# A change to a kernel

A Trainium2 kernel in raw Bass. Each change is traced through the code before it is run; then its result is given, and at the end why.

## The inputs

From the reference program:

~~~python
kernel_name = 'mk_adj_ffn_d1_adj_r2_70d53b'
~~~

The reference program's inputs, by name, type and shape:

~~~text
x: float32 [16, 512, 128]
adj: float32 [16, 512, 512]
L0_gnn_w_se: float32 [3, 128]
L0_gnn_b_se: float32 [3]
L0_gnn_conv1_w: float32 [128, 128, 1]
L0_gnn_bn1_g: float32 [128]
L0_gnn_bn1_b: float32 [128]
L0_gnn_bn1_m: float32 [128]
L0_gnn_bn1_v: float32 [128]
L0_gnn_conv2_w: float32 [128, 128, 17]
L0_gnn_bn2_g: float32 [128]
L0_gnn_bn2_b: float32 [128]
L0_gnn_bn2_m: float32 [128]
L0_gnn_bn2_v: float32 [128]
L0_gnn_w_msg: float32 [128, 128]
L0_gnn_b_msg: float32 [128]
L0_gnn_w_ih: float32 [384, 256]
L0_gnn_b_ih: float32 [384]
L0_gnn_w_hh: float32 [384, 128]
L0_gnn_b_hh: float32 [384]
L0_ffn_gamma: float32 [128]
L0_ffn_beta: float32 [128]
L0_ffn_Wr: float32 [128, 8]
L0_ffn_br: float32 [8]
L0_ffn_W1: float32 [8, 128, 256]
L0_ffn_b1: float32 [8, 256]
L0_ffn_W2: float32 [8, 256, 128]
L0_ffn_b2: float32 [8, 128]
~~~

## The kernel

This version passes the check below. Parts that the changes do not touch are left out, as marked.

~~~python
from contextlib import ExitStack
import numpy as np
import concourse.bass as bass
from concourse import mybir
F32 = mybir.dt.float32
F32R = mybir.dt.float32r
U32 = mybir.dt.uint32
I32 = mybir.dt.int32
ALU = mybir.AluOpType
ACT = mybir.ActivationFunctionType
AX = mybir.AxisListType
P = 128
GRAPHS = 16
NODES = 512
NT = NODES // P
TOKENS = GRAPHS * NODES
TAPS = 17
PAD = TAPS // 2
SPACE = 3
S_ROWS = [0, SPACE, 2 * SPACE, 3 * SPACE, 64, 64 + SPACE, 96, 96 + SPACE]
EXPERTS = 8
HALVES = 2
TOP = 2
EPS = 1e-5
TILE = 256
TT = TILE // P
SLOTS = 4
RING = 2 * SLOTS
TILES = TOKENS * TOP // TILE + EXPERTS - 1
LAST = TILES - (SLOTS * (GRAPHS - 1) - (EXPERTS - 1))
STREAMED = SLOTS * (GRAPHS - 1)
TAKEN = SLOTS * TILE
REGION = TOKENS + 4 * P
ROW = 144
R_W = P
R_ID = P + EXPERTS
DUMMY = EXPERTS * REGION
SE, CONV1, MSG = 0, 1, 2
CONV_A = 3
TAPS_A = (TAPS + 1) // 2
CONV_B = CONV_A + TAPS_A
TAPS_B = TAPS // 2
IH = CONV_B + TAPS_B
HH = IH + 6
CONV_S = HH + 3
SPLIT_BLOCKS = CONV_S + TAPS_B
W1 = HH + 3
W2 = W1 + 16
BLOCKS = W2 + 16
WCOLS = BLOCKS * P
HALF = NODES // 2
PADDED = NODES + 2 * PAD
(V_G1, V_G2, V_V1, V_V2, V_B1, V_B2, V_M1, V_M2, V_IH, V_HH, V_GAMMA, V_BETA, V_SE, V_EB1, V_BR, V_BM,
 V_WR, V_EB2) = (0, 1, 2, 3, 4, 5, 6, 7, 8, 11, 14, 15, 16, 17, 33, 33 + EXPERTS, 34 + EXPERTS, 34 + 2 * EXPERTS)
VCOLS = V_EB2 + EXPERTS
D_SC1, D_SC2, D_BI1, D_BI2, D_R, D_Z, D_P1, D_P2, D_N = range(9)
C_ID = 0
C_TRI = C_ID + P
C_DU = C_TRI + P
C_DV = C_DU + 1
C_IOTA = C_DV + 1
C_HALF = C_IOTA + EXPERTS + 1
C_BASE = C_HALF + 2 * NT
C_START = C_BASE + EXPERTS
C_TID = C_START + EXPERTS
C_STEP = C_TID + NT
C_TRI8 = C_STEP + LAST
C_OH = C_TRI8 + EXPERTS * EXPERTS
CCOLS = C_OH + EXPERTS * EXPERTS
# ... lines 70 to 72 left out
X_OH = X_B2 + 1
XCOLS = 272
ROUTER_GAP = 3
ROUTER_PRE = 12
ROUTER_STEPS = 20
TAB_STEPS = 16
LAST_STEPS = 15
# ... lines 80 to 98 left out
def pad_rows():
    r = np.zeros((SLOTS, TILE, ROW), np.float32)
    r[:, :, R_ID] = (TOKENS + np.arange(TILE)).astype(np.uint32).view(np.float32)
    return r.reshape(SLOTS * TILE, ROW)
def gnn_moe(nc, x, adj_t, weights, vectors, consts, pads, routed, w1_all, w2_all, out):
    x_v = x.rearrange("g (t p) d -> g p t d", p=P)
    adj_v = adj_t.rearrange("g (t p) n -> g p t n", p=P)
    out_v = out[0:TOKENS, :].rearrange("(g t p) d -> g p t d", p=P, t=NT)
    with ExitStack() as ctx:
        def sb(name, shape, dt=F32):
            return ctx.enter_context(nc.sbuf_tensor(name, shape, dt))
        def bank(name):
            return ctx.enter_context(nc.psum_tensor(name, [P, 512], F32))
        def sem(name):
            return ctx.enter_context(nc.semaphore(name))
        with ExitStack() as early:
            def once(name, shape, dt=F32):
                return early.enter_context(nc.sbuf_tensor(name, shape, dt))
# ... lines 117 to 124 left out
        w2_t = [sb(f"w2_t{i}", [P, XCOLS]) for i in range(RING)]
        yT = [sb(f"yT{i}", [P, TILE]) for i in range(2)]
        y_t = [sb(f"y_t{i}", [P, TT, P]) for i in range(RING)]
        xT_h = [sb(f"xT_h{i}", [P, TILE], F32R) for i in range(2)]
        xT_l = [sb(f"xT_l{i}", [P, TILE], F32R) for i in range(2)]
        ge = [sb(f"ge{i}", [P, HALVES, TILE]) for i in range(2)]
        pick_w = [sb(f"pick_w{i}", [P, TT, EXPERTS]) for i in range(2)]
        own_w = [sb(f"own_w{i}", [P, TT]) for i in range(2)]
# ... lines 133 to 142 left out
        x_ln = sb("x_ln", [P, NT, P])
        x_res = sb("x_res", [P, NT, P])
        adj = sb("adj", [P, NT, NODES])
        st = sb("st", [P, 2, NT, 6])
# ... lines 147 to 190 left out
        at_f = sb("at_f", [P, NT, 2])
        at_u = sb("at_u", [P, NT * 2], U32)
        t_c = sb("t_c", [1, EXPERTS], I32)
        t_q = sb("t_q", [1, EXPERTS], I32)
        t_a = sb("t_a", [1, EXPERTS])
        t_d = sb("t_d", [1, EXPERTS])
        t_tri = sb("t_tri", [1, EXPERTS, EXPERTS])
        t_cum = sb("t_cum", [1, EXPERTS])
        t_z = sb("t_z", [1, EXPERTS + 1])
        t_le = sb("t_le", [1, LAST, EXPERTS])
        t_e = sb("t_e", [1, LAST])
        t_oh = sb("t_oh", [1, LAST, EXPERTS + 1])
        t_s = sb("t_s", [1, LAST])
        t_mc = sb("t_mc", [1, EXPERTS + 1])
        t_tk = sb("t_tk", [1, EXPERTS])
        t_start = sb("t_start", [1, LAST], I32)
        t_expert = sb("t_expert", [1, LAST], I32)
        t_pad = sb("t_pad", [1, EXPERTS], I32)
        parts = {
            "first": (SE, 3, w_raw[:, (TAPS + TAPS_B) * P:(TAPS + TAPS_B + 3) * P]),
            "conv_s": (CONV_S, TAPS_B, w_raw[:, TAPS * P:(TAPS + TAPS_B) * P]),
            "conv_a": (CONV_A, TAPS_A, w_raw[:, 0:TAPS_A * P]),
            "conv_b": (CONV_B, TAPS_B, w_raw[:, TAPS_A * P:TAPS * P]),
            "gates": (IH, 9, gates_raw[:]),
        }
        G0, G1, G2, H0, H1, Y, C2, M = (bank(n) for n in ("G0", "G1", "G2", "H0", "H1", "Y", "C2", "M"))
        DIST = (G2, G1, G0, M)
        LOGITS, RANKS, COUNTS = C2[:, 0:32], C2[:, 32:64], C2[:, 64:64 + EXPERTS]
        XT, HID, YO = (H1, G2), (H0, G0), (Y, G1)
        w_loaded, w_hi_done, w_lo_done = (
            {name: sem(f"{what}_{name}") for name in parts} for what in ("w_loaded", "w_hi", "w_lo"))
        vec_loaded, cst_loaded = sem("vec_loaded"), sem("cst_loaded")
# ... lines 223 to 228 left out
        pads_stored = sem("pads_stored")
        x_ln_loaded, x_res_loaded, adj_loaded, out_set, rows_out = map(
            sem, ("x_ln_loaded", "x_res_loaded", "adj_loaded", "out_set", "rows_out"))
        pe_xnT, pe_xT, pe_conv1, pe_s, pe_msg, pe_router, pe_dist, pe_rank, pe_conv2, pe_msgT = map(
            sem, ("pe_xnT", "pe_xT", "pe_conv1", "pe_s", "pe_msg", "pe_router", "pe_dist", "pe_rank",
# ... lines 234 to 246 left out
        nmp_split, gate_step, gru_step, xc_base = map(sem, ("nmp_split", "gate_step", "gru_step", "xc_base"))
        tab_step = sem("tab_step")
        xt_in = [sem(f"xt_in{i}") for i in range(RING)]
        w1_in = [sem(f"w1_in{i}") for i in range(RING)]
# ... lines 251 to 254 left out
        def hi(block, width=P):
            return w_hi[:, block * P:block * P + width]
        def lo(block, width=P):
            return w_lo[:, block * P:block * P + width]
        def is_graph(g, n):
            return isinstance(g, int) and g == n
        def flat(tile):
            return tile[:, :, :].rearrange("p t d -> p (t d)")
        def tile_of(at, j):
            g, pair, odd = at
            if j == SLOTS:
                return SLOTS * (g - 2), SLOTS * odd, 16 * pair
            return SLOTS * (g - 3) + j, SLOTS * (1 - odd) + j, 16 * (pair if odd else pair - 1)
        def last_tiles():
            for n in range(STREAMED - SLOTS, STREAMED + LAST):
                yield n, n % RING, 16 * (n // RING + 1), n % 2
        def run(engine, iteration):
            for g in range(4):
                iteration((g, g // 2, g % 2), gnn=True, tail=g > 0, more=True, moe=g > 2)
            with engine.Fori(2, GRAPHS // 2 - 1) as pair:
                for odd in range(2):
                    iteration((2 * pair + odd, pair, odd), gnn=True, tail=True, more=True, moe=True)
            for g in range(GRAPHS - 2, GRAPHS + 1):
                iteration((g, g // 2, g % 2), gnn=g < GRAPHS, tail=True, more=g < GRAPHS - 1, moe=True)
        block = ctx.enter_context(nc.Block())
        @block.sync
        def _(sp):
            def load(name):
                first, blocks, raw = parts[name]
                sp.dma_start(raw, weights[:, first * P:(first + blocks) * P]).then_inc(w_loaded[name], 16)
            sp.dma_start(x_ln[:], x_v[0]).then_inc(x_ln_loaded, 16)
            sp.dma_start(vec[:], vectors).then_inc(vec_loaded, 16)
            sp.dma_start(cst[:], consts).then_inc(cst_loaded, 16)
            for name in ("first", "conv_a", "conv_b"):
                load(name)
            sp.dma_start(adj[:], adj_v[0]).then_inc(adj_loaded, 16)
            load("gates")
            sp.dma_start(w1_raw[:], weights[:, W1 * P:(W1 + 16) * P]).then_inc(w1_loaded, 16)
            sp.dma_start(w2_s[:, :, 0:2 * P],
                         weights[:, W2 * P:(W2 + 16) * P].rearrange("p (e h) -> p e h", e=EXPERTS)).then_inc(w2_loaded, 16)
            sp.dma_start(routed[DUMMY:DUMMY + SLOTS * TILE, :], pads).then_inc(pads_stored, 16)
            sp.dma_start(out[TOKENS:TOKENS + TILE, :], pads[0:TILE, 0:P]).then_inc(out_set, 16)
            def tile_loads(j, at, e):
                sp.dma_start(xt[j][:], routed[bass.ds(at, TILE), :].rearrange("(t p) c -> p t c", p=P)).then_inc(
                    xt_in[j], 16)
                sp.dma_start(w1_t[j][:].bitcast(F32), w1_all[bass.ds(e, 1), :, :].rearrange("e p h -> p (e h)")).then_inc(
                    w1_in[j], 16)
                sp.dma_start(w2_t[j][:], w2_all[bass.ds(e, 1), :, :].rearrange("e p h -> p (e h)")).then_inc(w2_in[j], 16)
            def choice(i):
                at = sp.value_load(t_start[0:1, i:i + 1], min_val=0, max_val=DUMMY + (SLOTS - 1) * TILE)
                e = sp.value_load(t_expert[0:1, i:i + 1], min_val=0, max_val=EXPERTS - 1)
                return at, e
            def iteration(at, gnn, tail, more, moe):
                g, pair, odd = at
                d = g - 1
                def slot(j):
                    if moe and not is_graph(g, 3):
                        sp.wait_ge(added, 16 * TT * (SLOTS * (g - 4) + j + 1))
                    tile_loads(SLOTS * odd + j, *chosen[j])
                if is_graph(g, 1):
                    sp.wait_ge(w12_ready, 2)
                    sp.dma_start(w1_all.rearrange("e p h -> p e h"), w1_s[:].bitcast(F32)).then_inc(w12_stored, 16)
                    sp.dma_start(w2_all.rearrange("e p h -> p e h"), w2_s[:]).then_inc(w12_stored, 16)
                if tail:
                    sp.wait_ge(x1_ready, d + 1)
                    sp.dma_start(out_v[d], x1[:]).then_inc(out_set, 16)
                if gnn:
                    if moe or is_graph(g, 2):
                        sp.wait_ge(tab_step, TAB_STEPS * (g - 1))
                    sp.dma_start(x_res[:], x_v[g]).then_inc(x_res_loaded, 16)
                if more:
                    sp.wait_ge(a_prod, NT * g + NT)
                    sp.dma_start(adj[:], adj_v[g + 1]).then_inc(adj_loaded, 16)
                if more and not is_graph(g, GRAPHS - 2):
                    sp.wait_ge(xl_ready, g + 2)
                    sp.dma_start(x_ln[:], x_v[g + 2]).then_inc(x_ln_loaded, 16)
                if is_graph(g, 2):
                    sp.wait_ge(w12_stored, 32)
                    sp.wait_ge(pads_stored, 16)
                if moe or is_graph(g, 2):
                    if is_graph(g, GRAPHS):
                        sp.wait_ge(tab_step, TAB_STEPS * (g - 1))
                    chosen = [choice(j) for j in range(SLOTS)]
                    sp.wait_ge(rows_out, 16 * NT * TOP * (g - 1))
                    for j in range(SLOTS):
                        slot(j)
            sp.wait_ge(xl_ready, 1)
            sp.dma_start(x_ln[:], x_v[1]).then_inc(x_ln_loaded, 16)
            run(sp, iteration)
            sp.wait_ge(tab_step, TAB_STEPS * (GRAPHS - 1) + LAST_STEPS)
            for e in range(EXPERTS):
                at = sp.value_load(t_pad[0:1, e:e + 1], min_val=e * REGION, max_val=e * REGION + TOKENS)
                sp.dma_start(routed[bass.ds(at, TILE), :], pads[0:TILE, :]).then_inc(pads_stored, 16)
            sp.wait_ge(rows_out, 16 * NT * TOP * GRAPHS)
            sp.wait_ge(pads_stored, 16 * (EXPERTS + 1))
            for i in range(LAST):
                n = STREAMED + i
                at, e = choice(i)
                sp.wait_ge(added, 16 * TT * (n - RING + 1))
                tile_loads(n % RING, at, e)
            sp.wait_ge(added, 16 * TT * (STREAMED + LAST))
        @block.tensor
        def _(pe):
            ident = cst[:, C_ID:C_ID + P]
            def product(psum, w, rhs_h, rhs_l, start=True, stop=True):
                pe.matmul(psum, hi(w), rhs_h, start=start, stop=False)
                pe.matmul(psum, hi(w), rhs_l, start=False, stop=False)
                return pe.matmul(psum, lo(w), rhs_h, start=False, stop=stop)
            def transposes(psum, tile):
                for t in range(NT):
                    last = pe.transpose(psum[:, t * P:(t + 1) * P], tile[:, t * P:(t + 1) * P], ident)
                return last
            def row_transposes(psum, tile, blocks):
                for t in range(blocks):
                    last = pe.transpose(psum[:, t * P:(t + 1) * P], tile[:, t, 0:P], ident)
                return last
            def conv_sum(a, b):
                for i in range(a, b):
                    w = CONV_S + i if i < TAPS_B else CONV_A + i
                    last = product(C2[:, 0:HALF], w, cv_h[:, 2, i:i + HALF], cv_l[:, 2, i:i + HALF],
                                   start=(i == 0), stop=(i == TAPS_A - 1))
                if b == TAPS_A:
                    last.then_inc(pe_conv_s, 1)
            def conv_diff(a, b):
                for k in range(a, b):
                    h, i = divmod(k, TAPS_A)
                    last = product(C2[:, h * HALF:(h + 1) * HALF], CONV_A + k, cv_h[:, h, i:i + HALF],
                                   cv_l[:, h, i:i + HALF], start=(i == 0), stop=(k in (TAPS_A - 1, TAPS - 1)))
                if b == TAPS:
                    last.then_inc(pe_conv2, 1)
            def dist(j):
                pe.matmul(DIST[j][:], u_s[:, j * P:(j + 1) * P], v_s[:], start=True, stop=True).then_inc(pe_dist, 1)
            def turn(n, j, loads, s=0, free=1):
                pe.wait_ge(xt_in[j], loads)
                if not is_graph(n, 0):
                    pe.wait_ge(xT_split, n + 1 - free)
                row_transposes(XT[s], xt[j], TT).then_inc(pe_xtT, 1)
            def hidden(n, j, loads, s=0, free=1):
                w, x_h, x_l = w1_t[j], xT_h[j % 2], xT_l[j % 2]
                pe.wait_ge(xT_split, n + 1)
                pe.wait_ge(w1_in[j], loads)
                if not is_graph(n, 0):
                    pe.wait_ge(gelu_done, n + 1 - free)
                for h in range(HALVES):
                    psum = HID[s][:, h * TILE:(h + 1) * TILE]
                    pe.matmul(psum, w[:, h * P:(h + 1) * P], x_h[:], start=True, stop=False)
                    pe.matmul(psum, w[:, h * P:(h + 1) * P], x_l[:], start=False, stop=False)
                    last = pe.matmul(psum, w[:, (2 + h) * P:(3 + h) * P], x_h[:], start=False, stop=True)
                last.then_inc(pe_h, 1)
            def second(n, j, s=0, free=1):
                pe.wait_ge(gelu_done, n + 1)
                if not is_graph(n, 0):
                    pe.wait_ge(y_done, n + 1 - free)
                for h in range(HALVES):
                    last = pe.matmul(YO[s][:, 0:TILE], w2_t[j][:, h * P:(h + 1) * P], ge[j % 2][:, h, :],
                                     start=(h == 0), stop=(h == HALVES - 1))
                last.then_inc(pe_y, 1)
            def back(n, j, s=0):
                pe.wait_ge(yT_done, n + 1)
                for t in range(TT):
                    last = pe.transpose(YO[s][:, TILE + t * P:TILE + (t + 1) * P], yT[j % 2][:, t * P:(t + 1) * P], ident)
                last.then_inc(pe_yT, 1)
            def first(g):
                pe.wait_ge(xlT_split, g + 1)
                if not is_graph(g, 0):
                    pe.wait_ge(nmp_split, g)
                product(G0[:], CONV1, xlT_h[:], xlT_l[:]).then_inc(pe_conv1, 1)
            def head(g):
                if not is_graph(g, 0):
                    pe.wait_ge(r_tanh, g)
                product(G2[:], SE, xlT_h[:], xlT_l[:]).then_inc(pe_s, 1)
                if not is_graph(g, 0):
                    pe.wait_ge(z_tanh, g)
                product(G1[:], MSG, xlT_h[:], xlT_l[:]).then_inc(pe_msg, 1)
            def iteration(at, gnn, tail, more, moe):
                g, pair, odd = at
                d = g - 1
                def tile_a(j):
                    if moe:
                        hidden(*tile_of(at, j))
                    if moe or (is_graph(g, 2) and j == SLOTS - 1):
                        turn(*tile_of(at, j + 1))
                    if moe and not is_graph(tile_of(at, j)[0], 0):
                        n = tile_of(at, j)[0] - 1
                        back(n, (tile_of(at, j)[1] - 1) % RING)
                def tile_b(j):
                    if moe:
                        second(*tile_of(at, j)[0:2])
# ... lines 443 to 532 left out
                if gnn:
                    pe.wait_ge(nmp_split, g + 1)
                    product(G2[:], IH + 3, nm_h, nm_l, start=False).then_inc(pe_r, 1)
                    product(G1[:], IH + 4, nm_h, nm_l, start=False).then_inc(pe_z, 1)
                if more:
                    first(g + 1)
                tile_a(3)
                if gnn:
                    if tail:
                        pe.wait_ge(tab_step, TAB_STEPS * d + 1)
                    product(C2[:], IH + 2, xc_h[:], xc_l[:], stop=False)
                    product(C2[:], IH + 5, nm_h, nm_l, start=False).then_inc(pe_n, 1)
                if more:
                    head(g + 1)
# ... lines 547 to 572 left out
        def _(act):
            def w_hi_part(name):
                first, blocks, raw = parts[name]
                if name == "conv_s":
                    act.wait_ge(conv_summed, 1)
                else:
                    act.wait_ge(w_loaded[name], 16)
                nc.scalar.copy(w_hi[:, first * P:(first + blocks) * P], raw).then_inc(w_hi_done[name], 1)
            def turned(n, j, s=0):
                act.wait_ge(pe_xtT, n + 1)
                if not isinstance(n, int) or n >= 2:
                    act.wait_ge(pe_h, n - 1)
                nc.scalar.copy(xT_h[j % 2][:], XT[s][:, 0:TILE]).then_inc(xT_hi, 1)
            def gelu(n, j, loads, s=0):
                act.wait_ge(w2_in[j], loads)
                act.wait_ge(pe_h, n + 1)
                if not isinstance(n, int) or n >= 2:
                    act.wait_ge(pe_y, n - 1)
                for h in range(HALVES):
                    last = nc.scalar.activation(ge[j % 2][:, h, :], HID[s][:, h * TILE:(h + 1) * TILE], ACT.Gelu,
                                                bias=w2_t[j][:, X_B1 + h:X_B1 + h + 1])
                last.then_inc(gelu_done, 1)
            def results(n, j, s=0):
                act.wait_ge(pe_y, n + 1)
                if not isinstance(n, int) or n >= 2:
                    act.wait_ge(pe_yT, n - 1)
                nc.scalar.activation(yT[j % 2][:], YO[s][:, 0:TILE], ACT.Identity,
                                     bias=w2_t[j][:, X_B2:X_B2 + 1]).then_inc(yT_done, 1)
            def turned_hi(graph):
                act.wait_ge(pe_xT, graph + 1)
                nc.scalar.copy(xlT_h[:], M[:]).then_inc(xlT_hi, 1)
            def first(g):
                act.wait_ge(pe_conv1, g + 1)
                if not is_graph(g, 0):
                    act.wait_ge(diff_split, g)
                nc.scalar.activation(h1[:, PAD:PAD + NODES], G0[:], ACT.Relu, scale=dv[:, D_SC1:D_SC1 + 1],
                                     bias=dv[:, D_BI1:D_BI1 + 1]).then_inc(h1_f32, 1)
            def iteration(at, gnn, tail, more, moe):
                g, pair, odd = at
                d = g - 1
                def tile_turned(j):
                    if moe or (is_graph(g, 2) and j == SLOTS):
                        turned(*tile_of(at, j)[0:2])
                def tile_gelu(j):
                    if moe:
                        gelu(*tile_of(at, j))
                def tile_results(j):
                    if moe and not is_graph(tile_of(at, 0)[0] + j, -1):
                        results(tile_of(at, 0)[0] + j, (tile_of(at, 0)[1] + j) % RING)
# ... lines 622 to 726 left out
        def _(pool):
            def w_lo_part(name):
                first, blocks, raw = parts[name]
                cols = slice(first * P, (first + blocks) * P)
                pool.wait_ge(w_hi_done[name], 1)
                nc.gpsimd.tensor_tensor(w_lo[:, cols], raw, w_hi[:, cols].bitcast(F32),
                                        ALU.subtract).then_inc(w_lo_done[name], 1)
            def after_waits(i):
                nc.gpsimd.tensor_tensor(pool_spare[:, i:i + 1], cst[:, 0:1], cst[:, 1:2], ALU.add)
            def add(n, j):
                pool.wait_ge(y_done, n + 1)
                if not is_graph(n, 0):
                    pool.wait_ge(added, 16 * TT * n)
                if not isinstance(n, int):
                    after_waits(j)
                for t in range(TT):
                    nc.gpsimd.indirect_dma_start(
                        out=out, out_offset=bass.IndirectOffsetOnAxis(
                            ap=xt[j][:, t, R_ID:R_ID + 1].bitcast(U32), axis=0),
                        in_=y_t[j][:, t, :], in_offset=None, compute_op=ALU.add).then_inc(added, 16)
            def powers(a, b):
                nc.gpsimd.tensor_tensor(rs[:, a:b], ve[:, a:b], cst[:, C_HALF:C_HALF + b - a], ALU.pow).then_inc(rstd, 1)
            def iteration(at, gnn, tail, more, moe):
                g, pair, odd = at
                d = g - 1
                def tile_add(j):
                    if moe and not is_graph(tile_of(at, 0)[0] + j, -1):
                        add(tile_of(at, 0)[0] + j, (tile_of(at, 0)[1] + j) % RING)
                if more:
                    pool.wait_ge(ln1_step, 3 * g + 6)
                if tail:
                    pool.wait_ge(ln2_step, 3 * d + 3)
                powers(0 if tail else NT, 2 * NT if more else NT)
                if moe:
                    pool.wait_ge(out_set, 16 * (g - 1))
                tile_add(-1)
                if gnn:
                    pool.wait_ge(both_f32, g + 1)
                    pool.wait_ge(xlT_f32, g + 1)
                    if tail:
                        pool.wait_ge(gru_step, 3 * d + 3)
                    pairs = "p (m h) -> p m h"
                    nc.gpsimd.tensor_tensor(xc[:].rearrange(pairs, h=2), xlT[:].rearrange(pairs, h=2),
                                            both.unsqueeze(2).broadcast_to([P, HALF, 2]),
                                            ALU.add).then_inc(xc_base, 1)
                tile_add(0)
                tile_add(1)
                if tail:
                    pool.wait_ge(rt_step, ROUTER_STEPS * d + ROUTER_STEPS)
                    if not isinstance(g, int):
                        after_waits(RING)
                    for t in range(NT):
                        for k in range(TOP):
                            n = t * TOP + k
                            nc.gpsimd.indirect_dma_start(
                                out=routed, out_offset=bass.IndirectOffsetOnAxis(ap=at_u[:, n:n + 1], axis=0),
                                in_=row[:, t, :], in_offset=None).then_inc(rows_out, 16)
                tile_add(2)
            nc.gpsimd.memset(row[:], 0.0).then_inc(zeroed, 1)
# ... lines 786 to 800 left out
            add(STREAMED - SLOTS - 1, (STREAMED - SLOTS - 1) % RING)
            pool.wait_ge(out_set, 16 * (GRAPHS + 1))
            for n, j, loads, s in last_tiles():
                add(n, j)
        @block.vector
        def _(dve):
            def w_lo_part(name):
                first, blocks, raw = parts[name]
                cols = slice(first * P, (first + blocks) * P)
                dve.wait_ge(w_hi_done[name], 1)
                nc.vector.tensor_tensor(w_lo[:, cols], raw, w_hi[:, cols].bitcast(F32),
                                        ALU.subtract).then_inc(w_lo_done[name], 1)
            def split(src, dst_h, dst_l, hi_done, lo_done, g):
                nc.vector.tensor_copy(dst_h, src).then_inc(hi_done, 1)
                dve.wait_ge(hi_done, g + 1)
                nc.vector.tensor_tensor(dst_l, src, dst_h.bitcast(F32), ALU.subtract).then_inc(lo_done, 1)
            def stack(tile, src, pattern, a=0, b=P):
                return nc.vector.scalar_tensor_tensor(out=tile[a:b, :], in0=tile[a:b, :].bitcast(F32),
                                                      scalar=cst[a:b, pattern:pattern + 1], in1=src[a:b, :],
                                                      op0=ALU.mult, op1=ALU.add)
            def over(ap, axis, shape):
                return ap.unsqueeze(axis).broadcast_to(shape)
            def carry_wait():
                nc.vector.memset(spare[:], 0.0)
            def statistics(src, which, step, g, scale, bias):
                for t in range(NT):
                    last = nc.vector.bn_stats(st[:, which, t, :], src[:, t, :])
                last.then_inc(step, 1)
                dve.wait_ge(step, 3 * g + 1)
                carry_wait()
                for t in range(NT):
                    last = nc.vector.bn_aggr(mv[:, which, t, :], st[:, which, t, :])
                last.then_inc(step, 1)
                dve.wait_ge(step, 3 * g + 2)
                nc.vector.tensor_scalar(ve[:, which * NT:(which + 1) * NT], mv[:, which, :, 1], scale, bias, ALU.mult,
                                        ALU.add).then_inc(step, 1)
            def statistics_x(graph):
                dve.wait_ge(x_ln_loaded, 16 * graph + 16)
                statistics(x_ln, 1, ln1_step, graph, 1.0, EPS)
            def normalize_x(graph):
                dve.wait_ge(rstd, graph + 1)
                for t in range(NT):
                    last = nc.vector.tensor_scalar(xl[:, t, :], x_ln[:, t, :], mv[:, 1, t, 0:1],
                                                   rs[:, NT + t:NT + t + 1], ALU.subtract, ALU.mult)
                last.then_inc(xl_ready, 1)
            def split_lo(graph):
                dve.wait_ge(xlT_hi, graph + 1)
                nc.vector.tensor_tensor(xlT_l[:], M[:], xlT_h[:].bitcast(F32), ALU.subtract).then_inc(xlT_split, 1)
            def router_steps(d):
                done = [0]
                def step(instruction, wait=True):
                    done[0] += 1
                    instruction.then_inc(rt_step, 1)
                    if wait:
                        dve.wait_ge(rt_step, ROUTER_STEPS * d + done[0])
                def choose():
                    dve.wait_ge(pe_router, d + 1)
                    step(nc.vector.tensor_tensor(lg[:], LOGITS.rearrange("p (t e) -> p t e", t=NT),
                                                 over(br_b[:], 1, [P, NT, EXPERTS]), ALU.add))
                    carry_wait()
                    for t in range(NT):
                        last = nc.vector.max(top[:, t, :], lg[:, t, :])
                    step(last)
                    step(nc.vector.tensor_tensor(gap[:], top[:, :, 0], top[:, :, 1], ALU.subtract), wait=False)
                    assert done[0] == ROUTER_GAP
                    for t in range(NT):
                        last = nc.vector.max_index(top_i[:, t, :], top[:, t, :], lg[:, t, :])
                    step(last)
                    step(nc.vector.tensor_copy(pick[:], top_i[:, :, 0:2]))
                    hots = hot[:, :, :, :].rearrange("p t k e -> p (t k) e")
                    picks = pick[:, :, :].rearrange("p t k -> p (t k)")
                    step(nc.vector.tensor_tensor(hots, over(cst[:, C_IOTA:C_IOTA + EXPERTS], 1, [P, NT * 2, EXPERTS]),
                                                 over(picks, 2, [P, NT * 2, EXPERTS]), ALU.is_equal))
                    step(nc.vector.tensor_copy(pre[:, 0, :], pre[:, NT, :].bitcast(F32)), wait=False)
                    step(nc.vector.tensor_tensor(sel[:], hot[:, :, 0, :], hot[:, :, 1, :], ALU.add))
                    for t in range(NT):
                        step(nc.vector.tensor_tensor(pre[:, t + 1, :], pre[:, t, :].bitcast(F32),
                                                     sel[:, t, :].bitcast(F32), ALU.add), wait=(t < NT - 1))
                    assert done[0] == ROUTER_PRE
                def place():
                    hots = hot[:, :, :, :].rearrange("p t k e -> p (t k) e")
                    step(nc.vector.tensor_scalar(tid[:], tid[:], float(NODES), None, ALU.add), wait=False)
                    dve.wait_ge(gap_tanh, d + 1)
                    nc.vector.tensor_scalar(w12[:, :, 0], gap_t[:], 0.5, 0.5, ALU.mult, ALU.add)
                    step(nc.vector.tensor_scalar(w12[:, :, 1], gap_t[:], -0.5, 0.5, ALU.mult, ALU.add))
                    w12s = w12[:, :, :].rearrange("p t k -> p (t k)")
                    step(nc.vector.tensor_tensor(hot_w[:, :, :, :].rearrange("p t k e -> p (t k) e"), hots,
                                                 over(w12s, 2, [P, NT * 2, EXPERTS]), ALU.mult))
                    step(nc.vector.tensor_tensor(row[:, :, R_W:R_W + EXPERTS], hot_w[:, :, 0, :], hot_w[:, :, 1, :],
                                                 ALU.add))
                    step(nc.vector.tensor_copy(row[:, :, R_ID].bitcast(U32), tid[:]), wait=False)
                    dve.wait_ge(pe_rank, d + 1)
                    step(nc.vector.tensor_tensor(hot_w[:], hot[:], over(RANKS.rearrange("p (t e) -> p t e", t=NT), 2,
                                                                        [P, NT, 2, EXPERTS]), ALU.mult))
                    step(nc.vector.tensor_reduce(at_f[:].rearrange("p t k -> p (t k)"),
                                                 hot_w[:, :, :, :].rearrange("p t k e -> p (t k) e"), AX.X, ALU.add))
                    step(nc.vector.tensor_copy(at_u[:], at_f[:].rearrange("p t k -> p (t k)")), wait=False)
                    assert done[0] == ROUTER_STEPS
                return choose, place
            def table_steps(d, tiles):
                first = TAB_STEPS * d
                done = [0]
                every = tiles == LAST
                def step(instruction, wait=True):
                    done[0] += 1
                    instruction.then_inc(tab_step, 1)
                    if wait:
                        dve.wait_ge(tab_step, first + done[0])
                def count():
                    step(nc.vector.tensor_scalar(t_c[:], COUNTS[0:1, :], float(TILE - 1) if every else 0.0, None,
                                                 ALU.add), wait=False)
                def tables():
                    dve.wait_ge(tab_step, first + 1)
                    s_e = [1, tiles, EXPERTS]
                    s_e1 = [1, tiles, EXPERTS + 1]
                    steps = cst[0:1, C_STEP:C_STEP + tiles]
                    oh, ends = t_oh[:, 0:tiles, :], t_le[:, 0:tiles, :]
                    if every:
                        step(nc.vector.tensor_scalar(t_pad[:], t_c[:], -float(TILE - 1), None, ALU.add), wait=False)
                    step(nc.vector.tensor_scalar(t_q[:], t_c[:], -TILE, None, ALU.bitwise_and))
                    step(nc.vector.tensor_tensor(t_a[:], t_q[:], t_d[:], ALU.subtract))
                    step(nc.vector.tensor_tensor(t_tri[:], cst[0:1, C_TRI8:C_TRI8 + 64].rearrange(
                        "p (e f) -> p e f", f=EXPERTS), over(t_a[:], 1, [1, EXPERTS, EXPERTS]), ALU.mult))
                    step(nc.vector.tensor_reduce(t_cum[:], t_tri[:], AX.X, ALU.add))
                    step(nc.vector.tensor_tensor(t_z[:, 0:EXPERTS], t_q[:], t_cum[:], ALU.subtract), wait=False)
                    step(nc.vector.tensor_tensor(ends, over(t_cum[:], 1, s_e), over(steps, 2, s_e), ALU.is_le))
                    step(nc.vector.tensor_reduce(t_e[:, 0:tiles], ends, AX.X, ALU.add))
                    step(nc.vector.tensor_scalar(t_expert[:, 0:tiles], t_e[:, 0:tiles], float(EXPERTS - 1), None,
                                                 ALU.min), wait=False)
                    step(nc.vector.tensor_tensor(oh, over(cst[0:1, C_IOTA:C_IOTA + EXPERTS + 1], 1, s_e1),
                                                 over(t_e[:, 0:tiles], 2, s_e1), ALU.is_equal))
                    step(nc.vector.tensor_tensor(oh, oh, over(t_z[:], 1, s_e1), ALU.mult))
                    step(nc.vector.tensor_reduce(t_s[:, 0:tiles], oh, AX.X, ALU.add))
                    if every:
                        step(nc.vector.tensor_tensor(t_s[:, 0:tiles], t_s[:, 0:tiles], steps, ALU.add))
                        step(nc.vector.tensor_scalar(t_start[:, 0:tiles], t_s[:, 0:tiles], float(DUMMY), None, ALU.min),
                             wait=False)
                        assert done[0] == LAST_STEPS
                        return
                    step(nc.vector.tensor_tensor(t_start[:, 0:tiles], t_s[:, 0:tiles], steps, ALU.add), wait=False)
                    step(nc.vector.tensor_scalar(t_mc[:, 1:], t_cum[:], float(TAKEN), None, ALU.min))
                    step(nc.vector.tensor_tensor(t_tk[:], t_mc[:, 1:], t_mc[:, 0:EXPERTS], ALU.subtract))
                    step(nc.vector.tensor_tensor(t_d[:], t_d[:], t_tk[:], ALU.add), wait=False)
                    assert done[0] == TAB_STEPS
                return count, tables
            def operands_lo(g):
                dve.wait_ge(uv_hi, g + 1)
                stack(u_s, s_f, C_DU, 0, 96)
                stack(v_s, s_f, C_DV, 0, 64)
                stack(v_s, s_f, C_DV, 96, P).then_inc(uv_split, 1)
            def tile_lo(n, j, s=0):
                dve.wait_ge(xT_hi, n + 1)
                nc.vector.tensor_tensor(xT_l[j % 2][:], XT[s][:, 0:TILE], xT_h[j % 2][:].bitcast(F32),
                                        ALU.subtract).then_inc(xT_split, 1)
            def own_weight(n, j, loads):
                dve.wait_ge(w2_in[j], loads)
                dve.wait_ge(xt_in[j], loads)
                nc.vector.tensor_tensor(pick_w[j % 2][:], xt[j][:, :, R_W:R_W + EXPERTS],
                                        over(w2_t[j][:, X_OH:X_OH + EXPERTS], 1, [P, TT, EXPERTS]),
                                        ALU.mult).then_inc(own_step, 1)
                dve.wait_ge(own_step, n + 1)
                nc.vector.tensor_reduce(own_w[j % 2][:], pick_w[j % 2][:], AX.X, ALU.add).then_inc(own_done, 1)
            def weigh(n, j, s=0):
                dve.wait_ge(pe_yT, n + 1)
                dve.wait_ge(own_done, n + 1)
                nc.vector.tensor_tensor(y_t[j][:], YO[s][:, TILE:2 * TILE].rearrange("p (t d) -> p t d", t=TT),
                                        over(own_w[j % 2][:], 2, [P, TT, P]), ALU.mult).then_inc(y_done, 1)
            def first(g):
                dve.wait_ge(h1_f32, g + 1)
                split(h1[:, 1:PADDED:2], cv_h[:, 2, :], cv_l[:, 2, :], odd_hi, odd_split, g)
            def differences(g):
                nc.vector.tensor_tensor(diff[:, 0, :], h1[:, 0:PADDED:2], h1[:, 1:PADDED:2], ALU.subtract)
                nc.vector.tensor_tensor(diff[:, 1, :], h1[:, 2:PADDED + 2:2], h1[:, 1:PADDED:2],
                                    ALU.subtract).then_inc(diff_f32, 1)
                dve.wait_ge(diff_f32, g + 1)
                split(diff[:], cv_h[:, 0:2, :], cv_l[:, 0:2, :], diff_hi, diff_split, g)
            def iteration(at, gnn, tail, more, moe):
                g, pair, odd = at
                d = g - 1
                if tail:
                    choose, place = router_steps(d)
                    count, tables = table_steps(d, LAST if is_graph(d, GRAPHS - 1) else SLOTS)
                if is_graph(g, 1):
                    dve.wait_ge(w1_hi, 1)
                    nc.vector.scalar_tensor_tensor(
                        out=w1_s[:, :, 2 * P:4 * P], in0=w1_raw[:].rearrange("p (e h) -> p e h", e=EXPERTS),
                        scalar=vec[:, V_GAMMA:V_GAMMA + 1], in1=w1_s[:, :, 0:2 * P].bitcast(F32), op0=ALU.mult,
                        op1=ALU.subtract).then_inc(w12_ready, 1)
                    dve.wait_ge(w2_loaded, 16)
                    dve.wait_ge(pe_b1, 1)
                    nc.vector.tensor_tensor(w2_s[:, :, X_B1:X_B1 + HALVES],
                                            H0[:, 0:16].rearrange("p (e h) -> p e h", h=HALVES),
                                            vec[:, V_EB1:V_EB1 + 16].rearrange("p (e h) -> p e h", h=HALVES),
                                            ALU.add).then_inc(b1_set, 1)
                    nc.vector.tensor_copy(w2_s[:, :, X_B2], vec[:, V_EB2:V_EB2 + EXPERTS])
                    nc.vector.tensor_copy(w2_s[:, :, X_OH:X_OH + EXPERTS],
                                          cst[:, C_OH:C_OH + 64].rearrange("p (e f) -> p e f", f=EXPERTS))
                    nc.vector.memset(w2_s[:, :, X_OH + EXPERTS:], 0.0).then_inc(w12_ready, 1)
                def tile_split(j):
                    if moe or (is_graph(g, 2) and j == SLOTS):
                        tile_lo(*tile_of(at, j)[0:2])
                def tile_own(j):
                    if moe:
                        own_weight(*tile_of(at, j))
                def tile_weigh(j):
                    if moe and not is_graph(tile_of(at, 0)[0] + j, -1):
                        weigh(tile_of(at, 0)[0] + j, (tile_of(at, 0)[1] + j) % RING)
                tile_split(1)
                if gnn:
                    operands_lo(g)
                if tail:
                    dve.wait_ge(pe_outT, d + 1)
                    dve.wait_ge(x_res_loaded, 16 * d + 16)
                    dve.wait_ge(out_set, 16 * d + 16)
                    if not is_graph(d, 0):
                        dve.wait_ge(xn_ready, d)
                    nc.vector.scalar_tensor_tensor(out=flat(x1), in0=G0[:], scalar=0.5, in1=flat(x_res), op0=ALU.mult,
                                                   op1=ALU.add).then_inc(x1_ready, 1)
                    dve.wait_ge(x1_ready, d + 1)
                    statistics(x1, 0, ln2_step, d, 1.0 + EPS, EPS * EPS)
                tile_own(0)
                if tail:
                    dve.wait_ge(rstd, g + 2)
                    nc.vector.scalar_tensor_tensor(out=nb[:], in0=mv[:, 0, :, 0], scalar=-1.0, in1=rs[:, 0:NT],
                                                   op0=ALU.mult, op1=ALU.mult).then_inc(nb_done, 1)
                if more:
                    normalize_x(g + 1)
                if gnn:
                    dve.wait_ge(adj_loaded, 16 * g + 16)
                    for j in range(NT):
                        dve.wait_ge(exp_done, NT * g + j + 1)
                        nc.vector.tensor_tensor(ex[:, j, :], ex[:, j, :], adj[:, j, :], ALU.mult).then_inc(a_prod, 1)
                tile_weigh(0)
                tile_split(2)
                tile_own(1)
                if gnn:
                    dve.wait_ge(pe_conv2, g + 1)
                    dve.wait_ge(xc_base, g + 1)
                    pairs = xc[:].rearrange("p (m h) -> p m h", h=2)
                    nc.vector.scalar_tensor_tensor(out=pairs, in0=C2[:].rearrange("p (h m) -> p m h", h=2),
                                                   scalar=dv[:, D_SC2:D_SC2 + 1], in1=pairs, op0=ALU.mult,
                                                   op1=ALU.add).then_inc(xc_pre, 1)
                if more:
                    split_lo(g + 1)
                if gnn:
                    dve.wait_ge(xc_hi, g + 1)
                    nc.vector.scalar_tensor_tensor(out=xc_l[:], in0=xc[:], scalar=0.0, in1=xc_h[:].bitcast(F32),
                                                   op0=ALU.max, op1=ALU.subtract).then_inc(xc_split, 1)
                if tail:
                    choose()
                tile_weigh(1)
                if more and not is_graph(g, GRAPHS - 2):
                    statistics_x(g + 2)
                if gnn:
# ... lines 1055 to 1058 left out
                if tail:
                    place()
                    count()
                if gnn:
                    dve.wait_ge(r_tanh, g + 1)
# ... lines 1064 to 1073 left out
                    nc.vector.tensor_tensor(tr[:], tr[:], C2[:], ALU.add).then_inc(gate_step, 1)
                tile_split(4)
                tile_weigh(2)
                tile_own(3)
                if gnn:
                    dve.wait_ge(n_tanh, g + 1)
                    nc.vector.scalar_tensor_tensor(out=tz[:], in0=tz[:], scalar=-1.0, in1=nn[:], op0=ALU.add,
                                                   op1=ALU.mult).then_inc(gru_step, 1)
                    dve.wait_ge(gru_step, 3 * g + 2)
                    nc.vector.tensor_tensor(gr[:], gr[:], tz[:], ALU.subtract).then_inc(gru_step, 1)
                if more:
                    first(g + 1)
                tile_weigh(3)
                if more:
                    differences(g + 1)
                if tail:
                    tables()
            nc.vector.memset(u_s[96:P, :].bitcast(F32), -0.5)
            nc.vector.memset(v_s[64:96, :].bitcast(F32), -0.5).then_inc(rows_set, 1)
            nc.vector.memset(ones_r[:].bitcast(F32), 1.0)
            nc.vector.memset(t_mc[:], 0.0)
            nc.vector.memset(t_z[:], float(DUMMY))
            dve.wait_ge(vec_loaded, 16)
            nc.vector.tensor_scalar(dv[:, D_P1:D_P2 + 1], vec[:, V_V1:V_V2 + 1], EPS, None, ALU.add).then_inc(dv_step, 1)
            nc.vector.tensor_tensor(dv[:, D_R:D_Z + 1], vec[:, V_IH:V_IH + 2], vec[:, V_HH:V_HH + 2],
                                    ALU.add).then_inc(dv_step, 1)
            nc.vector.tensor_copy(beta_b[:], vec[:, V_BETA:V_BETA + 1].broadcast_to([P, P])).then_inc(beta_set, 1)
            nc.vector.tensor_scalar(wr_g[:], vec[:, V_WR:V_WR + EXPERTS], vec[:, V_GAMMA:V_GAMMA + 1], None,
                                    ALU.mult).then_inc(beta_set, 1)
            nc.vector.tensor_scalar(dv[:, D_N:D_N + 1], vec[:, V_HH + 2:V_HH + 3], 0.5, None,
                                    ALU.mult).then_inc(dv_step, 1)
            dve.wait_ge(dv_step, 3)
            nc.vector.tensor_scalar(dv[:, D_R:D_Z + 1], dv[:, D_R:D_Z + 1], 0.5, None, ALU.mult)
            dve.wait_ge(dv_pow, 1)
            nc.vector.tensor_tensor(dv[:, D_SC1:D_SC2 + 1], vec[:, V_G1:V_G2 + 1], dv[:, D_P1:D_P2 + 1],
# ... lines 1109 to 1145 left out
def kernel(**inputs):
# ... lines 1147 to 1152 left out
    def put(block, value):
        w[:value.shape[0], block * P:block * P + value.shape[1]] = value
# ... lines 1155 to 1158 left out
    for tap in range(TAPS):
        put((CONV_B if tap % 2 else CONV_A) + tap // 2, g["conv2_w"][:, :, tap].T)
    for gate in range(3):
        rows = slice(gate * P, (gate + 1) * P)
# ... lines 1163 to 1197 left out
    args = [nc.dram_tensor(n, t.shape, F32, kind="ExternalInput").ap() for n, t in arrays.items()]
    routed = nc.dram_tensor("routed", (DUMMY + SLOTS * TILE, ROW), F32, kind="Internal").ap()
    w1_all = nc.dram_tensor("w1_all", (EXPERTS, P, W1COLS), F32, kind="Internal").ap()
    w2_all = nc.dram_tensor("w2_all", (EXPERTS, P, XCOLS), F32, kind="Internal").ap()
    out = nc.dram_tensor("out", (TOKENS + TILE, P), F32, kind="ExternalOutput").ap()
# ... lines 1203 to 1206 left out
~~~

## The check

Each version is built for the chip and then run in the instruction-level simulator with its race detector on. The run must end, and the outputs must be finite and agree with the reference within bounds. A version can fail by a data race, a semaphore race, a deadlock, NaN or inf, wrong values, a read of memory that it has not written, or a refusal by the build. The simulator fills memory that was never written with NaN and refuses most reads of bytes that still belong to an earlier tile.

## Change 1, to the kernel above

~~~diff
--- before.py
+++ after.py
@@ -318,16 +318,16 @@
                 if tail:
                     sp.wait_ge(x1_ready, d + 1)
                     sp.dma_start(out_v[d], x1[:]).then_inc(out_set, 16)
-                if gnn:
-                    if moe or is_graph(g, 2):
-                        sp.wait_ge(tab_step, TAB_STEPS * (g - 1))
-                    sp.dma_start(x_res[:], x_v[g]).then_inc(x_res_loaded, 16)
                 if more:
                     sp.wait_ge(a_prod, NT * g + NT)
                     sp.dma_start(adj[:], adj_v[g + 1]).then_inc(adj_loaded, 16)
                 if more and not is_graph(g, GRAPHS - 2):
                     sp.wait_ge(xl_ready, g + 2)
                     sp.dma_start(x_ln[:], x_v[g + 2]).then_inc(x_ln_loaded, 16)
+                if gnn:
+                    if moe or is_graph(g, 2):
+                        sp.wait_ge(tab_step, TAB_STEPS * (g - 1))
+                    sp.dma_start(x_res[:], x_v[g]).then_inc(x_res_loaded, 16)
                 if is_graph(g, 2):
                     sp.wait_ge(w12_stored, 32)
                     sp.wait_ge(pads_stored, 16)
@@ -910,6 +910,7 @@
                     step(nc.vector.tensor_scalar(t_c[:], COUNTS[0:1, :], float(TILE - 1) if every else 0.0, None,
                                                  ALU.add), wait=False)
                 def tables():
+                    done[0] = 1
                     dve.wait_ge(tab_step, first + 1)
                     s_e = [1, tiles, EXPERTS]
                     s_e1 = [1, tiles, EXPERTS + 1]
@@ -1031,6 +1032,8 @@
                         dve.wait_ge(exp_done, NT * g + j + 1)
                         nc.vector.tensor_tensor(ex[:, j, :], ex[:, j, :], adj[:, j, :], ALU.mult).then_inc(a_prod, 1)
                 tile_weigh(0)
+                if tail and not is_graph(d, 0):
+                    table_steps(d - 1, SLOTS)[1]()
                 tile_split(2)
                 tile_own(1)
                 if gnn:
@@ -1086,7 +1089,7 @@
                 tile_weigh(3)
                 if more:
                     differences(g + 1)
-                if tail:
+                if tail and not more:
                     tables()
             nc.vector.memset(u_s[96:P, :].bitcast(F32), -0.5)
             nc.vector.memset(v_s[64:96, :].bitcast(F32), -0.5).then_inc(rows_set, 1)
~~~

### Trace

1. Hunk by hunk.
- Sync queue: the `x_res` load, with its `tab_step >= TAB_STEPS * (g - 1)` wait, moves behind the `adj` and `x_ln` loads.
- `tables()` gains `done[0] = 1`, so a fresh closure numbers its steps as if `count()` had run.
- Vector `iteration` gains, after `tile_weigh(0)`, `table_steps(d - 1, SLOTS)[1]()` for tail and d != 0. It writes `t_q`, `t_a`, `t_tri`, `t_cum`, `t_z`, `t_le`, `t_e`, `t_oh`, `t_s`, `t_start`, `t_expert`, `t_mc`, `t_tk` and `t_d`, and raises `tab_step`.
- The closing call becomes `if tail and not more: tables()`.

2. Does moving the `x_res` load break its WAR or stall anyone? The Vector engine reads `x_res` for graph d before `x1_ready` reaches d+1, and sync still waits `x1_ready, d + 1` first. The consumer waits `x_res_loaded, 16 * d + 16` in the following iteration. At g=0 and g=1 there is no table wait, as before. This closes on the `x1_ready` wait.

3. Can sync and Vector now wait on each other? At g=2, sync wants `tab_step >= 16`. Iteration 1 gives `count` = 1, and iteration 2 runs tables(0), adding 15, giving 16. Before that point Vector needs `adj_loaded` 48, issued in sync's iteration 1, and `exp_done`. At a middle trip, g=6, `tile_weigh(0)` concerns tile 4*(6-3)=12, whose loads sync issued in iteration 5. Sync's waits for `a_prod` and `xl_ready` are met by Vector lines ahead of the inserted call. No cycle appears in the printed lines; PE lines between are left out.

4. Does the step numbering fit? With `done[0] = 1`, the first SLOTS step becomes 2 and the last 16, so the assertion on `TAB_STEPS` holds. In iteration g, tables(g-2) precedes `count()` for d=g-1, so `tab_step` goes 16*(g-2)+1, then 16*(g-1), then 16*(g-1)+1. `t_c` is read before it is overwritten. PE's `tab_step >= TAB_STEPS * d + 1` is met by that count. At g=1, d=0 and the call is skipped. These trips are consistent.

5. Is `t_start` safe from being overwritten in the middle trips? Sync reads all four choices in iteration g before `slot(0)` loads tile 4*(g-2). Vector passes `tile_split(4)` for that tile in iteration g, through `xT_hi` and PE's `xt_in` wait, before tables(g-1) runs in iteration g+1. This chain closes the WAR for those trips.

6. Last trips. `run` passes `more=g < GRAPHS - 1`, false for both g=15 and g=16.
- g=15, d=14: the inserted call runs tables(13), reaching 224; `count()` makes 225; `tail and not more` runs tables(14), reaching 240.
- g=16, d=15: the inserted condition is still true, because tail is true and d is not 0. It runs tables(14) a second time, with first = 224.

7. What orders that second run? Its waits are for 225, 226, and so on, all already met at 240. `t_q` is written and `t_a` reads it next with no effective wait. The Trainium skill warns that the DRAIN does not make a same-engine read-after-write safe, so these dependent steps have no valid completion wait.

8. Who else touches those bytes? Sync at g=16 waits `tab_step >= 16 * 15 = 240`, met at the end of Vector's g=15. It then executes `choice(j)`, reading `t_start` and `t_expert`. Vector's repeated run writes `t_expert[:, 0:tiles]` and `t_start[:, 0:tiles]` in its own g=16. Vector's earlier `tile_weigh(0)` concerns tile 52, loaded in iteration 15, so it does not order sync's g=16 reads. Read and write of the same words are unordered: a data race.

9. Further effects. The repeat also adds `t_tk` to `t_d` a second time and raises `tab_step` to 255. Sync's final wait is `16 * 15 + LAST_STEPS = 255`, now met before `count()` and tables(15) have run. Its loads of `t_pad`, `t_start` and `t_expert` then lack their intended guard. The LAST tables' own first waits (241 onward) are also stale. With the repeated `t_d` update, wrong starts would follow as well.

10. Weighing: the g=16 repetition is certain, since both conditions are Python values. The earliest consequences are unordered table accesses on Vector and between Vector and sync's value loads. The wrong `t_d` and premature 255 come after them. The detector is expected to report a data race before any comparison; wrong values are the second possibility, a deadlock is not indicated.

Verdict before the run: it fails with a data race (chance of passing: 3 in 100).

### Result

The version failed with a data race.

~~~text
RaceCondition: Single-core race (core 0)
READ(t_q) without proper synchronization with prior op WRITE(t_q) which is DVE instruction #1669, but this READ is only synchronized with DVE instructions through #1666.
Prior Instruction I-7777 : DVE TensorScalarPtr wait:S[tab_step]>=225 out=[dt.int32@t_q_set:[[8, 1], [1, 8]]] in=[dt.int32@t_c_set:[[8, 1], [1, 8]], -256] op0=AluOpType.bitwise_and reverse0=False op1=AluOpType.bypass reverse1=False apply_transpose=False is_tensor_scalar_addr=False is_scalar_tensor_tensor=False is_tensor_tensor_scan=False negate_second_output=False  update:S[tab_step]++1
Current Instruction I-7779 : DVE TensorTensor wait:S[tab_step]>=226 out=[dt.float32@t_a_set:[[8, 1], [1, 8]]] in=[dt.int32@t_q_set:[[8, 1], [1, 8]], dt.float32@t_d_set:[[8, 1], [1, 8]]] op=AluOpType.subtract  update:S[tab_step]++1
~~~

## Trying a fix

Steps 6 and 7 found it. The message's `tab_step` waits for 225 and 226 belong to the repeated tables(14) at g=16, so `t_a` reads `t_q` behind a stale count. The inserted call must stop at g=16; `gnn` is false only there.

~~~diff
--- before.py
+++ after.py
@@ -1033,5 +1033,5 @@
                         nc.vector.tensor_tensor(ex[:, j, :], ex[:, j, :], adj[:, j, :], ALU.mult).then_inc(a_prod, 1)
                 tile_weigh(0)
-                if tail and not is_graph(d, 0):
+                if gnn and tail and not is_graph(d, 0):
                     table_steps(d - 1, SLOTS)[1]()
                 tile_split(2)
~~~

Each table now runs once: g=15 takes `tab_step` to 224, 225 and 240, and g=16 goes on to 241 and 255. Every step's wait again counts its own producer, and sync's final 255 again follows the last tables. Writes to `t_start` remain behind `tile_split(4)`. The remaining risk is a fault in the last iterations that the first one hid; the printed waits show none. Chance of passing: 92 in 100.

The patched version passed the check.

The run confirms that with `gnn` in the condition the version passes; nothing was run on a chip. The patch cures the fault: the second run of graph 14's tables is gone, not hidden behind a wait. Graphs 0 to 13 keep the postponed call and the `x_res` load its new place, so no part of the change is given up. Graph 14's tables still close g=15, as the change had it. The printed code shows no other place to mend.

## Why change 1 failed

The rule, from the code and message: a wait orders a read after a write only if its count cannot be reached without the producer's increment or one that is ordered after it. Before the change, `if tail: tables()` ran once in each iteration with a tail, later in the same iteration than that graph's `count()`, so each absolute count was reached by the step it was meant for.

A chip would be harmed too (not run): the repeat raises `tab_step` to 255 before tables(15) has run, so sync's loads of `t_pad`, `t_start` and `t_expert` lack their intended guard.

The trace in hindsight. The forecast was right, and steps 6 and 7 decided it. The message confirms the pair of accesses on Vector. It does not test step 8's race between sync and Vector on `t_start` and `t_expert`, nor step 9's premature 255 and second update of `t_d`; both follow from the printed code, and the patched version has neither, since the repeat is gone. Step 3 rested partly on left-out PE lines; the patched version keeps the same order of sync's loads and ended without a deadlock.

To carry over. When a call is postponed to the next loop iteration and a closing call is kept for the peeled end, list the argument of every call in the last two iterations: each must occur once, and each absolute semaphore wait must still need its own producer's increment or one that is ordered after it.
